# A change to a kernel

A Trainium2 kernel in raw Bass. Each change is traced through the code before it is run; then its result is given, and at the end why.

## The inputs

From the reference program:

~~~python
kernel_name = 'mk_adj_preln_d1_adj_r2_1c3452'
~~~

The reference program's inputs, by name, type and shape:

~~~text
x: float32 [2048, 256]
adj: int32 [2048, 2048]
nodemask: int32 [2048]
L0_gnn_h_target: float32 [2048, 256]
L0_gnn_ln1_scale: float32 [256]
L0_gnn_ln1_bias: float32 [256]
L0_gnn_Wq: float32 [256, 256]
L0_gnn_bq: float32 [256]
L0_gnn_Wk: float32 [256, 256]
L0_gnn_bk: float32 [256]
L0_gnn_Wv: float32 [256, 256]
L0_gnn_bv: float32 [256]
L0_gnn_Wo: float32 [256, 256]
L0_gnn_bo: float32 [256]
L0_gnn_ln2_scale: float32 [256]
L0_gnn_ln2_bias: float32 [256]
L0_gnn_W1: float32 [256, 1024]
L0_gnn_W2: float32 [1024, 256]
~~~

## The kernel

This version passes the check below. Parts that the changes do not touch are left out, as marked.

~~~python
from contextlib import ExitStack
import concourse.bass as bass
from concourse import mybir
F32 = mybir.dt.float32
F32R = mybir.dt.float32r
BF16 = mybir.dt.bfloat16
I32 = mybir.dt.int32
ACT = mybir.ActivationFunctionType
ALU = mybir.AluOpType
AX_X = mybir.AxisListType.X
P = 128
HEADS = 8
HD = 32
# ... lines 14 to 18 left out
LIMIT = 2.0e17
CHUNK = 512
TILES = CHUNK // P
RING = 8
SLOTS = 3
RSQRT_GUESS = 0x5F3759DF
NEWTON = 3
def graph_attention(nc, x, adj, nodemask, h_target, ln1_scale, ln1_bias, Wq, bq, Wk, bk, Wv, bv, Wo, bo,
                    ln2_scale, ln2_bias, W1, W2, out):
    S, D = x.shape
    FF = W1.shape[1]
    NCH = S // CHUNK
    ST = S // P
    DC = D // P
    FC = FF // P
    GROUPS = D // P
    PER = P // HD
    PAIRS = PER // 2
    GT = GROUPS * ST
    NT = NCH * GT
    QSCALE = float(HD) ** -0.5
    LAST = NCH - 1
# ... lines 41 to 51 left out
    out_rows = out.rearrange("(n p) d -> p n d", p=P)
# ... lines 53 to 62 left out
    with ExitStack() as ctx:
        def sb(name, shape, dt, scope=ctx):
            return scope.enter_context(nc.sbuf_tensor(name, shape, dt))
        def sem(name):
            return ctx.enter_context(nc.semaphore(name))
        slot = [ctx.enter_context(nc.psum_tensor(f"slot{i}", [P, 2, CHUNK], F32)) for i in range(SLOTS)]
        acc = ctx.enter_context(nc.psum_tensor("acc", [P, 2, CHUNK], F32))
        slot4 = [s[:].rearrange("p a (b c) -> p (a b) c", c=D) for s in slot]
        acc4 = acc[:].rearrange("p a (b c) -> p (a b) c", c=D)
        VECTORS = (ln1_scale, ln1_bias, bk, bq, ln2_scale, ln2_bias, bv)
        NV = DC * len(VECTORS) + ST
        ident = sb("ident", [P, P], F32)
        ones = sb("ones", [P, HD], F32)
        vec_rows = sb("vec_rows", [NV, P], F32)
        columns = sb("columns", [P, NV], F32)
        gamma1, beta1, kbias, qbias_raw, gamma2_col, beta2_col, bv_col = (
# ... lines 79 to 85 stand in the diff
        second_t = sb("second_t", [P, TILES, 2], F32)
# ... lines 87 to 93 left out
        largest = sb("largest", [P, 2 * NCH], F32)
        largest_all = sb("largest_all", [P, 1], F32)
        largest_one = sb("largest_one", [1, 1], F32)
        flag = sb("flag", [1, 1], I32)
# ... lines 98 to 105 stand in the diff
        with ExitStack() as late:
            yT_hi = sb("yT_hi", [P, DC, CHUNK], F32R, late)
            yT_lo = sb("yT_lo", [P, DC, CHUNK], F32R, late)
        maskT = sb("maskT", [P, 2, ST, CHUNK], BF16)
        att = ctx.enter_context(ExitStack())
        with ExitStack() as late:
# ... lines 112 to 118 stand in the diff
        k_lo = sb("k_lo", [P, GROUPS, S], F32R, att)
        V = sb("V", [P, ST, D], F32, att)
        with ExitStack() as late:
            w1_hi = sb("w1_hi", [P, DC, FF], F32R, late)
# ... lines 123 to 128 stand in the diff
        q_hi_last = sb("q_hi_last", [P, GROUPS, CHUNK], F32R, att)
        q_lo_last = sb("q_lo_last", [P, GROUPS, CHUNK], F32R, att)
        with ExitStack() as early:
            xs = sb("xs", [P, ST, D], F32, early)
# ... lines 133 to 138 left out
        with ExitStack() as slow:
# ... lines 140 to 147 left out
            slow_w1 = sb("slow_w1", [P, DC, FF], F32, slow)
            slow_w2 = sb("slow_w2", [P, FC, D], F32, slow)
            slow_x = sb("slow_x", [P, D], F32, slow)
            slow_y = sb("slow_y", [P, D], F32, slow)
# ... lines 152 to 157 stand in the diff
        sums_wide = sb("sums_wide", [P, CHUNK], F32, att)
        raw = maskT[:, (LAST - 1) % 2].rearrange("p i t -> p (i t)").bitcast(F32)
# ... lines 160 to 168 stand in the diff
        wv_in = sem("wv_in")
# ... lines 170 to 173 left out
        columns_made = sem("columns_made")
        node_row_in = sem("node_row_in")
        made = sem("made")
# ... lines 177 to 199 left out
        q_lo_out = sem("q_lo_out")
# ... lines 201 to 213 stand in the diff
        mask_made = sem("mask_made")
        scored = sem("scored")
        masked = sem("masked")
# ... lines 217 to 226 left out
        largest_made = sem("largest_made")
# ... lines 228 to 230 left out
        last_divided = sem("last_divided")
# ... lines 232 to 238 stand in the diff
        w2_lo_made = sem("w2_lo_made")
        attended = sem("attended")
# ... lines 241 to 247 stand in the diff
        gelu_hi = sem("gelu_hi")
# ... lines 249 to 256 stand in the diff
        flag_made = sem("flag_made")
        slow_loaded = sem("slow_loaded")
# ... lines 259 to 272 left out
        slow_mixed = sem("slow_mixed")
# ... lines 274 to 280 left out
        gate = {n: sem(f"gate_{n}") for n in ("sp", "pool", "act", "dve", "pe")}
        block = ctx.enter_context(nc.Block())
        def rows_of(c):
            return slice(c * TILES, (c + 1) * TILES)
# ... lines 285 to 292 left out
        def row_vector(v):
            return v.rearrange("(o d) -> o d", o=1).to_broadcast([P, D])
        def load_flag(engine, name):
# ... lines 296 to 301 stand in the diff
        TARGET = TARGET_A + 5
        LN2 = 2 * TILES + 3 + 3 * NEWTON + TILES
        SLOW_MIX = 8 + 3 * NEWTON + 5
        UG = PAIRS * ST
        UC = PAIRS * GT
        @block.sync
        def _(sp):
            def turn_mask(c, t):
# ... lines 310 to 316 stand in the diff
                if n:
# ... lines 318 to 341 left out
            for c in range(2):
                sp.dma_start(xs[:, rows_of(c), :], x_rows[:, rows_of(c), :]).then_inc(x_in[c], 16)
            sp.dma_start(wk[:], Wk.rearrange("(c p) n -> p c n", p=P)).then_inc(wk_in, 16)
            sp.dma_start(xs[:, rows_of(2), :], x_rows[:, rows_of(2), :]).then_inc(x_in[2], 16)
            sp.dma_start(wv[:], Wv.rearrange("(c p) n -> p c n", p=P)).then_inc(wv_in, 16)
# ... lines 347 to 361 stand in the diff
            sp.dma_start(ht_saved, htn[:]).then_inc(ht_kept, 16)
            turn_mask(1, 0)
            turn_mask(1, 1)
            sp.wait_ge(k_lo_out, GROUPS * NCH)
# ... lines 366 to 391 left out
            store_sums(LAST, 1)
            pack_sums(LAST)
            sp.wait_ge(used, NT)
            sp.wait_ge(kept, 16 * 3)
# ... lines 396 to 416 stand in the diff
                    sp.sem_inc(gate["sp"], 1)
                    sp.wait_ge(slow_summed, j + 1)
                    sp.sem_inc(gate["sp"], 1)
                    for dst, src in ((slow_q_hi, q_hi_saved), (slow_q_lo, q_lo_saved)):
# ... lines 421 to 426 left out
                    sp.sem_inc(gate["sp"], 1)
# ... lines 428 to 431 left out
        def _(pool):
# ... lines 433 to 465 left out
            def divide(c, g):
                pool.wait_ge(inverses_in, 16 * GROUPS * (c + 1))
                pool.wait_ge(context_out, GROUPS * c + g + 1)
                cc = context[:, g, cols_of(c)]
                nc.gpsimd.tensor_tensor(cc, cc, inverse[:, g, :], ALU.mult).then_inc(divided, 1)
# ... lines 471 to 483 left out
            for c in range(NCH):
                for g in range(GROUPS):
                    for i in ADDED[1:]:
                        for pair in range(PAIRS):
                            add_up(c, g, i, pair)
                        n = c + 1 + g
                        if i in (ADDED[4], ADDED[6]) and n < NCH and (c or g):
# ... lines 491 to 532 stand in the diff
                    pool.dma_start(slow_adj[:].rearrange("p a s -> p (a s)"),
                                   adj_rows[bass.ds(j, 1)].rearrange("o p s -> (o p) s")).then_inc(slow_adj_in, 16)
        @block.scalar
        def _(act):
# ... lines 537 to 592 left out
            normalise_source(0)
# ... lines 594 to 599 stand in the diff
            rectify(3)
# ... lines 601 to 625 left out
            target_root(3)
# ... lines 627 to 635 stand in the diff
                act.wait_ge(masked, u + 1)
                p = probs[:, u % RING]
                nc.scalar.activation(p, p, ACT.Exp).then_inc(exped, 1)
            def evacuate_context(G):
                c, g = G // GROUPS, G % GROUPS
                act.wait_ge(context_done, G + 1)
                nc.scalar.copy(context[:, g, cols_of(c)], acc[:, 0, :]).then_inc(context_out, 1)
            def evacuate_sums(G):
                act.wait_ge(closed, G + 1)
# ... lines 645 to 708 stand in the diff
                with act.Fori(0, ST) as j:
                    for h in range(HEADS):
                        act.wait_ge(slow_maxed, j * (2 * HEADS) + 2 * h + 2)
                        nc.scalar.activation(row, row, ACT.Exp, bias=slow_max[:, 1:2]).then_inc(slow_exped, 1)
# ... lines 713 to 729 left out
        def _(dve):
# ... lines 731 to 803 left out
            def queries_lo(c):
                hi, lo = queries_at(c)
                for g in range(GROUPS):
                    dve.wait_ge(q_hi_out, GROUPS * c + g + 1)
                    nc.vector.scalar_tensor_tensor(out=lo[:, g, :], in0=(acc if c == 0 else slot[1 + c % 2])[:, g, :],
                                                   scalar=qbias[:, g:g + 1], in1=hi[:, g, :].bitcast(F32),
                                                   op0=ALU.add, op1=ALU.subtract).then_inc(q_lo_out, 1)
            def test_mask(t):
# ... lines 812 to 817 stand in the diff
            centre(1)
            dve.wait_ge(columns_made, 1)
            nc.vector.tensor_scalar(nodes[:], columns[:, NV - ST:NV], 1.0, None, ALU.is_equal).then_inc(nodes_made, 1)
# ... lines 821 to 839 left out
            source_affine(2)
# ... lines 841 to 846 stand in the diff
            target_scale(1)
# ... lines 848 to 857 left out
            queries_lo(1)
# ... lines 859 to 870 stand in the diff
                nc.vector.reciprocal(sums[:], sums[:]).then_inc(inverted, 1)
                dve.wait_ge(inverted, c + 1)
                nc.vector.tensor_reduce(largest[:, 2 * c + 1:2 * c + 2], sums[:], AX_X, ALU.max
                                        ).then_inc(largest_made, 1)
            def mask(u):
# ... lines 876 to 882 left out
                if u >= RING:
                    previous = (u - RING) // PAIRS
                    dve.wait_ge(used, previous + 1)
                    if place(previous)[2] in ADDED:
                        dve.wait_ge(added, added_through(previous, u % PAIRS))
                m = maskT[:, c % 2, i:i + 1, :].to_broadcast([P, 2, CHUNK])
                nc.vector.scalar_tensor_tensor(out=probs[:, u % RING], in0=m, scalar=MASKED if c else CEILING,
# ... lines 890 to 908 stand in the diff
                nc.vector.tensor_scalar(va, second[:, :, 1:2], EPS, None, ALU.add).then_inc(norm_y, 1)
                dve.wait_ge(norm_y, done + 1)
                nc.vector.tensor_scalar(rs.bitcast(I32), va.bitcast(I32), 1, None, ALU.arith_shift_right
                                        ).then_inc(norm_y, 1)
                dve.wait_ge(norm_y, done + 2)
                nc.vector.tensor_scalar(rs.bitcast(I32), rs.bitcast(I32), -1, RSQRT_GUESS, ALU.mult, ALU.add
                                        ).then_inc(norm_y, 1)
                dve.wait_ge(norm_y, done + 3)
                for k in range(NEWTON):
                    nc.vector.tensor_tensor(ne, rs, rs, ALU.mult).then_inc(norm_y, 1)
                    dve.wait_ge(norm_y, done + 4 + 3 * k)
                    nc.vector.scalar_tensor_tensor(out=ne, in0=va, scalar=-0.5, in1=ne, op0=ALU.mult, op1=ALU.mult
                                                   ).then_inc(norm_y, 1)
                    dve.wait_ge(norm_y, done + 5 + 3 * k)
                    nc.vector.scalar_tensor_tensor(out=rs, in0=ne, scalar=1.5, in1=rs, op0=ALU.add, op1=ALU.mult
                                                   ).then_inc(norm_y, 1)
                    dve.wait_ge(norm_y, done + 6 + 3 * k)
            def y_apply(c):
                for t in range(TILES):
                    y = htn[:, c * TILES + t, :]
# ... lines 929 to 990 stand in the diff
# ... lines 991 to 1040 left out
                    for k in range(NEWTON):
# ... lines 1042 to 1046 left out
                        nc.vector.scalar_tensor_tensor(out=sr, in0=sn, scalar=1.5, in1=sr, op0=ALU.add, op1=ALU.mult
                                                      ).then_inc(slow_mixed, 1)
                        dve.wait_ge(slow_mixed, base + 11 + 3 * k)
# ... lines 1050 to 1058 stand in the diff
                    dve.wait_ge(slow_stored, j * 16 + 16)
                    dve.sem_inc(gate["dve"], 1)
                    nc.vector.tensor_tensor(slow_result[:], y, slow_x[:], ALU.add).then_inc(slow_mixed, 1)
# ... lines 1062 to 1065 left out
        def _(pe):
            def turn(dst, src, t0, signal):
                for t in range(TILES):
                    for d in range(DC):
                        mm = pe.transpose(dst[:, d, t * P:(t + 1) * P], src[:, t0 + t, d * P:(d + 1) * P], ident[:])
                mm.then_inc(signal, 1)
            def turn_source(c):
# ... lines 1073 to 1075 left out
                turn(slot[0], xs, c * TILES, x_turned)
# ... lines 1077 to 1083 stand in the diff
                    pe.wait_ge(t_affine, DC * c)
                turn(acc if c == 0 else slot[0], htn, c * TILES, t_turned)
            def project(dst, w, hT, signal):
                for g in range(GROUPS):
                    for d in range(DC):
                        mm = pe.matmul(dst[:, g, :], w[:, d, g * P:(g + 1) * P], hT[:, d, :],
# ... lines 1090 to 1108 left out
            def queries(c):
# ... lines 1110 to 1112 left out
                elif c == 1:
                    pe.wait_ge(v_out, NCH)
                elif c == 2:
                    pe.wait_ge(k_lo_out, GROUPS * NCH)
# ... lines 1117 to 1122 stand in the diff
            pe.transpose(acc[:, 0, 0:NV], vec_rows[:], ident[0:NV, 0:NV]).then_inc(columns_turned, 1)
# ... lines 1124 to 1126 left out
            values(0)
# ... lines 1128 to 1133 stand in the diff
            keys(3)
# ... lines 1135 to 1139 left out
            queries(1)
# ... lines 1141 to 1159 stand in the diff
                    pe.wait_ge(t_affine, DC * NCH)
                    pe.wait_ge(q_lo_out, GROUPS * LAST)
                    pe.wait_ge(k_lo_out, GROUPS * NCH)
# ... lines 1163 to 1168 left out
                for n, (keys_part, queries_part) in enumerate(((k_hi, hi), (k_lo, hi), (k_hi, lo))):
                    for j in range(PER):
                        head = slice(HD * j, HD * j + HD)
                        mm = pe.matmul(slot[(PAIRS * k + j // 2) % SLOTS][:, j % 2, :],
                                       keys_part[head, g, i * P:(i + 1) * P], queries_part[head, g, :],
                                       start=(n == 0), stop=(n == 2), tile_position=(HD * j, 0))
                mm.then_inc(scored, 1)
            def weigh(k):
                c, g, i = place(k)
# ... lines 1178 to 1184 stand in the diff
                for j in range(PER):
                    h = g * PER + j
                    mm = pe.matmul(acc[HD * j:HD * j + HD, 0, :], V[:, i, h * HD:(h + 1) * HD],
# ... lines 1188 to 1193 left out
            def sum_weights(k):
                c, g, i = place(k)
                G = c * GROUPS + g
# ... lines 1197 to 1204 stand in the diff
                mm.then_inc(used, 1)
            def close(G):
                pe.wait_ge(added, OPS * (G + 1))
                for j in range(PER):
                    mm = pe.matmul(acc[HD * j:HD * j + HD, 1, :], ones[:], added_up[:, j // 2, j % 2, :],
# ... lines 1210 to 1226 stand in the diff
                    pe.wait_ge(last_divided, GROUPS)
                for t in range(TILES):
                    at = c * CHUNK + t * P
                    for d in range(DC):
                        mm = pe.matmul(dst[:, t, :], context[:, d, at:at + P], wo[:, d, :],
# ... lines 1232 to 1238 stand in the diff
                    scores(k + 2)
                if k == NT - 2:
                    attend(0)
# ... lines 1242 to 1245 left out
                    close(k // ST)
# ... lines 1247 to 1262 stand in the diff
                    for d in range(DC):
                        dst = slot[f % 2][:, f // 2 % 2, :]
                        pe.matmul(dst, w1_hi[:, d, fs], yT_hi[:, d, :], start=(d == 0), stop=False)
# ... lines 1266 to 1289 stand in the diff
                    turn_y(c + 1)
# ... lines 1291 to 1304 stand in the diff
                    pe.wait_ge(slow_q_in, j * 32 + 32)
# ... lines 1306 to 1368 left out
~~~

## The check

Each version is built for the chip and then run in the instruction-level simulator with its race detector on. The run must end, and the outputs must be finite and agree with the reference within bounds. A version can fail by a data race, a semaphore race, a deadlock, NaN or inf, wrong values, a read of memory that it has not written, or a refusal by the build. The simulator fills memory that was never written with NaN and refuses most reads of bytes that still belong to an earlier tile.

## Change 1, to the kernel above

~~~diff
--- before.py
+++ after.py
@@ -79,7 +79,7 @@
             columns[:, DC * n:DC * n + DC] for n in range(len(VECTORS)))
         nodes = sb("nodes", [P, ST], F32)
         qbias = sb("qbias", [P, GROUPS], F32)
-        hidden_bias = sb("hidden_bias", [P, FC], F32)
+        warm = sb("warm", [P, 1], F32)
         stats = sb("stats", [P, TILES, 6], F32)
         moments = sb("moments", [P, ST, 2], F32)
         second = sb("second", [P, TILES, 2], F32)
@@ -98,8 +98,6 @@
         sums = sb("sums", [P, PACK], F32)
         wo = sb("wo", [P, DC, D], F32)
         gamma1_row = sb("gamma1_row", [P, D], F32)
-        gamma2_row = sb("gamma2_row", [P, D], F32)
-        beta2_row = sb("beta2_row", [P, D], F32)
         rest_row = sb("rest_row", [P, D], F32)
         inverse = sb("inverse", [P, GROUPS, CHUNK], F32)
         htn = sb("htn", [P, ST, D], F32)
@@ -112,7 +110,7 @@
             g_hi = sb("g_hi", [P, FC, CHUNK], F32R, late)
             g_lo = sb("g_lo", [P, FC, CHUNK], F32R, late)
             xr = sb("xr", [P, TILES, D], F32, late)
-            xy = sb("xy", [P, TILES, D], F32, late)
+            out_T = sb("out_T", [P, DC, CHUNK], F32, late)
             g_full = sb("g_full", [P, 2, CHUNK], F32, late)
             result = sb("result", [P, TILES, D], F32, late)
         k_hi = sb("k_hi", [P, GROUPS, S], F32R, att)
@@ -123,6 +121,7 @@
             w1_lo = sb("w1_lo", [P, DC, FF], F32R, late)
             w2_hi = sb("w2_hi", [P, FC, D], F32R, late)
             w2_lo = sb("w2_lo", [P, FC, D], F32R, late)
+            yT = [sb(f"yT{i}", [P, DC, CHUNK], F32, late) for i in range(2)]
         q_hi = sb("q_hi", [P, GROUPS, EARLY], F32R, att)
         q_lo = sb("q_lo", [P, GROUPS, EARLY], F32R, att)
         adj_raw = sb("adj_raw", [P, 2, S], BF16, att)
@@ -152,6 +151,8 @@
             slow_yT = sb("slow_yT", [P, DC, P], F32, slow)
             slow_hidden = sb("slow_hidden", [P, FC, P], F32, slow)
             slow_result = sb("slow_result", [P, D], F32, slow)
+            slow_gamma = sb("slow_gamma", [P, D], F32, slow)
+            slow_beta = sb("slow_beta", [P, D], F32, slow)
         context = sb("context", [P, GROUPS, S], F32, att)
         probs = sb("probs", [P, RING, 2, CHUNK], F32, att)
         added_up = sb("added_up", [P, PAIRS, 2, CHUNK], F32, att)
@@ -160,9 +161,8 @@
         w1_raw = raw[:, 0:DC * FF].rearrange("p (c n) -> p c n", c=DC)
         w2_raw = raw[:, DC * FF:DC * FF + FC * D].rearrange("p (f d) -> p f d", f=FC)
         first = maskT[:, 1].rearrange("p i t -> p (i t)").bitcast(F32)
-        w1_first = first[:, 0:DC * FF].rearrange("p (c n) -> p c n", c=DC)
-        bv_wide = first[:, DC * FF:DC * FF + DC * P].rearrange("p (c n) -> p c n", c=DC)
-        bo_row = first[:, DC * FF + DC * P:DC * FF + DC * P + D]
+        bv_wide = first[:, 0:DC * P].rearrange("p (c n) -> p c n", c=DC)
+        bo_row = first[:, DC * P:DC * P + D]
         x_in = [sem(f"x_in{c}") for c in range(NCH)]
         ht_in = [sem(f"ht_in{c}") for c in range(NCH)]
         wk_in = sem("wk_in")
@@ -201,13 +201,11 @@
         ht_kept = sem("ht_kept")
         q_kept = sem("q_kept")
         kept = sem("kept")
-        w1_first_in = sem("w1_first_in")
         wo_in = sem("wo_in")
         rows_in = sem("rows_in")
         bv_spread = sem("bv_spread")
         rest_projected = sem("rest_projected")
         rest_made = sem("rest_made")
-        hidden_made = sem("hidden_made")
         adj_in = [sem("adj_in_even"), sem("adj_in_odd")]
         mask_turned = [sem("mask_turned_even"), sem("mask_turned_odd")]
         mask_tested = sem("mask_tested")
@@ -232,7 +230,6 @@
         residual = sem("residual")
         w1_in = sem("w1_in")
         w2_in = sem("w2_in")
-        w1_scaled = sem("w1_scaled")
         w1_hi_made = sem("w1_hi_made")
         w1_lo_made = sem("w1_lo_made")
         w2_hi_made = sem("w2_hi_made")
@@ -241,7 +238,7 @@
         mixed = sem("mixed")
         norm_y = sem("norm_y")
         y_turned = sem("y_turned")
-        y_hi_out = sem("y_hi_out")
+        y_out = sem("y_out")
         y_lo_out = sem("y_lo_out")
         widened = sem("widened")
         gelu_full = sem("gelu_full")
@@ -249,8 +246,9 @@
         gelu_lo = sem("gelu_lo")
         narrowed = sem("narrowed")
         x_again = sem("x_again")
-        y_scaled = sem("y_scaled")
-        xy_made = sem("xy_made")
+        joined = sem("joined")
+        out_turned = sem("out_turned")
+        warmed = sem("warmed")
         summed = sem("summed")
         stored = sem("stored")
         largest_turned = sem("largest_turned")
@@ -296,6 +294,7 @@
             engine.wait_ge(flag_made, 2)
             engine.sem_inc(gate[name], 1)
             return engine.value_load(flag[0:1, 0:1], min_val=0, max_val=1)
+        ATTENDED = {0: (1, slot4[1]), 2: (2, slot4[0]), 1: (3, acc4), 3: (4, slot4[2])}
         SECOND_A = 2 * TILES + 2
         SECOND = SECOND_A + 6
         TARGET_A = 2 * TILES + 1
@@ -310,7 +309,6 @@
                 n = c * TILES + t
                 sp.wait_ge(adj_in[n % 2], 16 * (n // 2 + 1))
                 if c == 1 and t == 0:
-                    sp.wait_ge(rest_projected, 1)
                     sp.wait_ge(rest_made, 2)
                 if c >= 2 and t == 0:
                     sp.wait_ge(masked, UC * (c - 1))
@@ -347,15 +345,13 @@
             sp.dma_start(xs[:, rows_of(3), :], x_rows[:, rows_of(3), :]).then_inc(x_in[3], 16)
             sp.dma_start(htn[:, rows_of(0), :], ht_rows[:, rows_of(0), :]).then_inc(ht_in[0], 16)
             sp.dma_start(wq[:], Wq.rearrange("(c p) n -> p c n", p=P)).then_inc(wq_in, 16)
+            sp.dma_start(wo[:], Wo.rearrange("(c p) n -> p c n", p=P)).then_inc(wo_in, 16)
+            for dst, src in ((rest_row[:], ln1_bias), (bo_row, bo), (gamma1_row[:], ln1_scale)):
+                sp.dma_start(dst, row_vector(src)).then_inc(rows_in, 16)
             turn_mask(0, 0)
             for c in range(1, NCH):
                 sp.dma_start(htn[:, rows_of(c), :], ht_rows[:, rows_of(c), :]).then_inc(ht_in[c], 16)
             turn_mask(0, 1)
-            sp.dma_start(w1_first, W1.rearrange("(c p) n -> p c n", p=P)).then_inc(w1_first_in, 16)
-            sp.dma_start(wo[:], Wo.rearrange("(c p) n -> p c n", p=P)).then_inc(wo_in, 16)
-            for dst, src in ((gamma1_row[:], ln1_scale), (rest_row[:], ln1_bias), (bo_row, bo),
-                             (gamma2_row[:], ln2_scale), (beta2_row[:], ln2_bias)):
-                sp.dma_start(dst, row_vector(src)).then_inc(rows_in, 16)
             turn_mask(0, 2)
             turn_mask(0, 3)
             sp.wait_ge(normed_t, ST)
@@ -396,21 +392,24 @@
             sp.dma_start(xr[:], x_rows[:, rows_of(0), :]).then_inc(x_again, 16)
             spread_inverse(LAST)
             for c in range(NCH):
+                for half in range(2):
+                    ts = slice(half * TILES // 2, (half + 1) * TILES // 2)
+                    sp.wait_ge(summed, TILES * c + (half + 1) * TILES // 2)
+                    sp.dma_start(out_rows[:, rows_of(c), :][:, ts, :], result[:, ts, :]).then_inc(stored, 16)
                 if c < LAST:
-                    sp.wait_ge(xy_made, c + 1)
                     sp.dma_start(xr[:], x_rows[:, rows_of(c + 1), :]).then_inc(x_again, 16)
-                sp.wait_ge(summed, TILES * (c + 1))
-                sp.dma_start(out_rows[:, rows_of(c), :], result[:]).then_inc(stored, 16)
             sp.wait_ge(ht_kept, 16)
             sp.wait_ge(q_kept, 16 * 4)
             general = load_flag(sp, "sp")
-            sp.wait_ge(stored, 16 * NCH)
+            sp.wait_ge(stored, 32 * NCH)
             with sp.If(general):
                 for dst, src in ((k_hi, k_hi_saved), (k_lo, k_lo_saved)):
                     sp.dma_start(dst[:].bitcast(F32), src).then_inc(slow_loaded, 16)
                 sp.dma_start(V[:], v_saved).then_inc(slow_loaded, 16)
                 sp.dma_start(slow_w1[:], W1.rearrange("(c p) n -> p c n", p=P)).then_inc(slow_loaded, 16)
                 sp.dma_start(slow_w2[:], W2.rearrange("(f p) n -> p f n", p=P)).then_inc(slow_loaded, 16)
+                sp.dma_start(slow_gamma[:], row_vector(ln2_scale)).then_inc(slow_loaded, 16)
+                sp.dma_start(slow_beta[:], row_vector(ln2_bias)).then_inc(slow_loaded, 16)
                 sp.sem_inc(slow_stored, 16)
                 with sp.Fori(0, ST) as j:
                     sp.wait_ge(slow_scored, j * HEADS + 1)
@@ -491,42 +490,24 @@
                             load_adj(n, 2 - 2 * g + (i == ADDED[6]))
                         elif i in (ADDED[4], ADDED[6]) and c == 0 and g == 0:
                             load_adj(1, 2 + (i == ADDED[6]))
-                    if c:
+                    if c and c < LAST:
                         divide(c - 1, g)
                     if c < LAST:
                         make_residual(c, g)
                     elif g == 0:
+                        divide(c - 1, 0)
+                        divide(c - 1, 1)
                         pool.wait_ge(w1_hi_made, 1)
                         nc.gpsimd.tensor_tensor(w1_lo[:], w1_raw, w1_hi[:].bitcast(F32), ALU.subtract
                                                 ).then_inc(w1_lo_made, 1)
-                    else:
-                        pool.wait_ge(w2_hi_made, 1)
-                        nc.gpsimd.tensor_tensor(w2_lo[:], w2_raw, w2_hi[:].bitcast(F32), ALU.subtract
-                                                ).then_inc(w2_lo_made, 1)
-            def finish_y(c):
-                y = htn[:, rows_of(c), :]
-                pool.wait_ge(norm_y, LN2 * (c + 1))
-                pool.wait_ge(y_turned, c + 1)
-                nc.gpsimd.tensor_tensor(y, y, gamma2_row[:, None, :].to_broadcast(wide), ALU.mult
-                                        ).then_inc(y_scaled, 1)
-                pool.wait_ge(y_scaled, 3 * c + 1)
-                nc.gpsimd.tensor_tensor(y, y, beta2_row[:, None, :].to_broadcast(wide), ALU.add
-                                        ).then_inc(y_scaled, 1)
-                pool.wait_ge(y_scaled, 3 * c + 2)
-                nc.gpsimd.tensor_tensor(y, y, nodes[:, rows_of(c)][:, :, None].to_broadcast(wide), ALU.mult
-                                        ).then_inc(y_scaled, 1)
-                if c:
-                    pool.wait_ge(summed, TILES * c)
-                pool.wait_ge(x_again, 16 * (c + 1))
-                pool.wait_ge(y_scaled, 3 * c + 3)
-                nc.gpsimd.tensor_tensor(xy[:], xr[:], y, ALU.add).then_inc(xy_made, 1)
+            pool.wait_ge(y_lo_out, DC)
+            pool.wait_ge(w2_hi_made, 1)
+            nc.gpsimd.tensor_tensor(w2_lo[:], w2_raw, w2_hi[:].bitcast(F32), ALU.subtract).then_inc(w2_lo_made, 1)
             make_residual(LAST, 0)
             make_residual(LAST, 1)
-            for c in range(NCH):
-                finish_y(c)
             general = load_flag(pool, "pool")
             with pool.If(general):
-                pool.wait_ge(slow_loaded, 16 * 5)
+                pool.wait_ge(slow_loaded, 16 * 7)
                 with pool.Fori(0, ST) as j:
                     pool.wait_ge(slow_masked, j * (PAIRS * HEADS) + 1)
                     pool.sem_inc(gate["pool"], 1)
@@ -594,6 +575,10 @@
             source_root(1)
             normalise_source(1)
             act.wait_ge(columns_made, 1)
+            act.wait_ge(made, 3)
+            for d in range(DC):
+                nc.scalar.activation(bv_wide[:, d, :], ident[:], ACT.Identity, bias=bv_col[:, d:d + 1], scale=0.0
+                                     ).then_inc(bv_spread, 1)
             keys_hi(0, [0])
             rectify(2)
             keys_hi(0, [1])
@@ -627,9 +612,6 @@
             normalise_target(3)
             queries_hi(1)
             target_affine(3)
-            for d in range(DC):
-                nc.scalar.activation(bv_wide[:, d, :], ident[:], ACT.Identity, bias=bv_col[:, d:d + 1], scale=0.0
-                                     ).then_inc(bv_spread, 1)
             queries_hi(2)
             queries_hi(3)
             def exponentials(u):
@@ -645,64 +627,59 @@
                 if G:
                     act.wait_ge(sums_stored, 16 * G)
                 nc.scalar.activation(sums_wide[:], acc[:, 1, :], ACT.Copy, bias=FLOOR).then_inc(sums_out, 1)
-            def weights(step):
+            def split_weights(step):
                 if step == 0:
                     act.wait_ge(w1_in, 16)
                     act.wait_ge(scored, GT * LAST)
                     act.wait_ge(q_kept, 16 * 4)
-                    for d in range(DC):
-                        nc.scalar.activation(w1_raw[:, d, :], w1_raw[:, d, :], ACT.Copy, scale=gamma2_col[:, d:d + 1]
-                                             ).then_inc(w1_scaled, 1)
-                elif step == 1:
-                    act.wait_ge(w1_scaled, DC)
                     nc.scalar.copy(w1_hi[:], w1_raw).then_inc(w1_hi_made, 1)
-                elif step == 2:
+                else:
                     act.wait_ge(w2_in, 16)
                     nc.scalar.copy(w2_hi[:], w2_raw).then_inc(w2_hi_made, 1)
             SIDE = {20: 0, 26: 1, 46: 2, 52: 3}
             for u in range(PAIRS * NT):
                 exponentials(u)
-                if u == 1:
-                    act.wait_ge(rest_projected, 1)
-                    nc.scalar.copy(hidden_bias[:], acc[:, 0, 0:FC]).then_inc(hidden_made, 1)
                 if u % UG == 0 and u:
                     evacuate_context(u // UG - 1)
                 if u % UG == 2 and u > 2:
                     evacuate_sums(u // UG - 1)
                 if u % UC in SIDE and u // UC < LAST:
                     make_mask(u // UC + 1, SIDE[u % UC])
-                elif u % UC in SIDE:
-                    weights(SIDE[u % UC])
+                elif u in (PAIRS * NT - 36, PAIRS * NT - 18):
+                    split_weights(int(u == PAIRS * NT - 18))
             evacuate_context(NCH * GROUPS - 1)
             evacuate_sums(NCH * GROUPS - 1)
-            def y_hi(c):
+            def y_affine(c):
                 act.wait_ge(y_turned, c + 1)
                 if c == 0:
                     act.wait_ge(w1_lo_made, 1)
                     act.wait_ge(kept, 16 * 3)
-                nc.scalar.copy(yT_hi[:], slot[2][:]).then_inc(y_hi_out, 1)
+                if c >= 2:
+                    act.wait_ge(joined, DC * (c - 1))
+                for d in range(DC):
+                    for dst in (yT_hi, yT[c % 2]):
+                        nc.scalar.activation(dst[:, d, :], slot[2][:, d, :], ACT.Identity, bias=beta2_col[:, d:d + 1],
+                                             scale=gamma2_col[:, d:d + 1]).then_inc(y_out, 1)
             def gelu(c):
+                if c:
+                    act.wait_ge(narrowed, DC * c)
                 for f in range(FC):
                     n = c * FC + f
                     act.wait_ge(widened, n + 1)
                     if n >= 2:
                         act.wait_ge(gelu_lo, n - 1)
-                    if c:
-                        act.wait_ge(narrowed, c)
                     h = slot[f % 2][:, f // 2 % 2, :]
-                    nc.scalar.activation(g_full[:, f % 2, :], h, ACT.Gelu_apprx_tanh, bias=hidden_bias[:, f:f + 1]
-                                         ).then_inc(gelu_full, 1)
-                    nc.scalar.activation(g_hi[:, f, :], h, ACT.Gelu_apprx_tanh, bias=hidden_bias[:, f:f + 1]
-                                         ).then_inc(gelu_hi, 1)
-            y_hi(0)
-            act.wait_ge(hidden_made, 1)
+                    nc.scalar.activation(g_full[:, f % 2, :], h, ACT.Gelu_apprx_tanh).then_inc(gelu_full, 1)
+                    nc.scalar.activation(g_hi[:, f, :], h, ACT.Gelu_apprx_tanh).then_inc(gelu_hi, 1)
+            nc.scalar.activation(warm[:], columns[:, 0:1], ACT.Gelu_apprx_tanh).then_inc(warmed, 1)
+            y_affine(0)
             for c in range(NCH):
                 gelu(c)
                 if c < LAST:
-                    y_hi(c + 1)
+                    y_affine(c + 1)
             general = load_flag(act, "act")
             with act.If(general):
-                act.wait_ge(slow_loaded, 16 * 5)
+                act.wait_ge(slow_loaded, 16 * 7)
                 act.sem_inc(slow_copied, 1)
                 act.sem_inc(slow_out, 1)
                 row = logits[:].rearrange("p a s -> p (a s)")
@@ -812,6 +789,12 @@
                 dve.wait_ge(mask_turned[t % 2], 16 * (t // 2 + 1))
                 m = maskT[:, 0, :, t * P:(t + 1) * P]
                 nc.vector.tensor_scalar(m, m, 0.0, MASKED, ALU.is_equal, ALU.mult).then_inc(mask_tested, 1)
+            def add_rest():
+                dve.wait_ge(rows_in, 16 * 3)
+                nc.vector.tensor_tensor(rest_row[:], rest_row[:], bo_row, ALU.add).then_inc(rest_made, 1)
+                dve.wait_ge(rest_made, 1)
+                dve.wait_ge(rest_projected, 1)
+                nc.vector.tensor_tensor(rest_row[:], rest_row[:], acc[:, 1, 0:D], ALU.add).then_inc(rest_made, 1)
             centre(0)
             dve.wait_ge(columns_turned, 1)
             nc.vector.tensor_copy(columns[:], acc[:, 0, 0:NV]).then_inc(columns_made, 1)
@@ -841,6 +824,7 @@
             mask_beta(3)
             target_stats(0)
             target_scale(0)
+            add_rest()
             keys_lo(2)
             source_affine(3)
             target_stats(1)
@@ -859,12 +843,6 @@
             test_mask(3)
             queries_lo(2)
             queries_lo(3)
-            def add_rest():
-                dve.wait_ge(rows_in, 16 * 5)
-                nc.vector.tensor_tensor(rest_row[:], rest_row[:], bo_row, ALU.add).then_inc(rest_made, 1)
-                dve.wait_ge(rest_made, 1)
-                dve.wait_ge(rest_projected, 1)
-                nc.vector.tensor_tensor(rest_row[:], rest_row[:], acc[:, 1, 0:D], ALU.add).then_inc(rest_made, 1)
             def invert(c):
                 dve.wait_ge(sums_in, 16 * (c + 1))
                 nc.vector.tensor_reduce(largest[:, 2 * c:2 * c + 1], sums[:], AX_X, ALU.max).then_inc(largest_made, 1)
@@ -890,19 +868,17 @@
                                                in1=slot[u % SLOTS][:], op0=ALU.add, op1=ALU.min).then_inc(masked, 1)
             for u in range(PAIRS * NT):
                 mask(u)
-                if u == 1:
-                    add_rest()
                 if u >= UC and u % UC == 10:
                     invert(u // UC - 1)
             def add_residual(c):
-                dve.wait_ge(attended, c + 1)
+                n, src = ATTENDED[c]
+                dve.wait_ge(attended, n)
                 dve.wait_ge(residual, 2 * c + 2)
                 y = htn[:, rows_of(c), :]
-                src = slot4[1] if c == 0 else acc4 if c == 1 else slot4[2]
                 nc.vector.tensor_tensor(y, src, y, ALU.add).then_inc(mixed, 1)
-                dve.wait_ge(mixed, c + 1)
             va, ne, rs = spread[:, 0:TILES, :], newton[:], rstd[:, 0:TILES, :]
             def y_stats(c):
+                dve.wait_ge(mixed, ATTENDED[c][0])
                 row_stats(htn, c * TILES, second, 0, norm_y, c * LN2)
             def y_root(c):
                 done = c * LN2 + 2 * TILES
@@ -929,62 +905,82 @@
                     nc.vector.tensor_scalar(y, y, second[:, t, 0:1], rs[:, t, :], ALU.subtract, ALU.mult
                                             ).then_inc(norm_y, 1)
             def turned_y_lo(c):
-                dve.wait_ge(y_hi_out, c + 1)
-                nc.vector.tensor_tensor(yT_lo[:], slot[2][:], yT_hi[:].bitcast(F32), ALU.subtract
-                                        ).then_inc(y_lo_out, 1)
+                for d in range(DC):
+                    dve.wait_ge(y_out, 2 * (DC * c + d + 1))
+                    nc.vector.tensor_tensor(yT_lo[:, d, :], yT[c % 2][:, d, :], yT_hi[:, d, :].bitcast(F32),
+                                            ALU.subtract).then_inc(y_lo_out, 1)
             def split_gelu(c, f):
                 dve.wait_ge(gelu_hi, c * FC + f + 1)
                 nc.vector.tensor_tensor(g_lo[:, f, :], g_full[:, f % 2, :], g_hi[:, f, :].bitcast(F32),
                                         ALU.subtract).then_inc(gelu_lo, 1)
+            def join(c):
+                if c:
+                    dve.wait_ge(out_turned, 2 * c)
+                for d in range(DC):
+                    dve.wait_ge(narrowed, DC * c + d + 1)
+                    nc.vector.tensor_tensor(out_T[:, d, :], acc[:, d, :], yT[c % 2][:, d, :], ALU.add
+                                            ).then_inc(joined, 1)
             def finish(c):
-                dve.wait_ge(narrowed, c + 1)
-                dve.wait_ge(xy_made, c + 1)
+                dve.wait_ge(x_again, 16 * (c + 1))
                 if c:
-                    dve.wait_ge(stored, 16 * c)
+                    dve.wait_ge(stored, 32 * c)
                 for t in range(TILES):
                     n = c * TILES + t
+                    dve.wait_ge(out_turned, 2 * c + t // 2 + 1)
                     nc.vector.scalar_tensor_tensor(out=result[:, t, :], in0=acc4[:, t, :], scalar=nodes[:, n:n + 1],
-                                                   in1=xy[:, t, :], op0=ALU.mult, op1=ALU.add).then_inc(summed, 1)
+                                                   in1=xr[:, t, :], op0=ALU.mult, op1=ALU.add).then_inc(summed, 1)
             def divide_last():
                 dve.wait_ge(inverses_in, 16 * GROUPS * NCH)
                 dve.wait_ge(context_out, GROUPS * NCH)
                 for g in range(GROUPS):
                     cc = context[:, g, cols_of(LAST)]
                     nc.vector.tensor_tensor(cc, cc, inverse[:, g, :], ALU.mult).then_inc(last_divided, 1)
+            def find_largest():
+                dve.wait_ge(largest_made, 2 * NCH)
+                nc.vector.tensor_reduce(largest_all[:], largest[:], AX_X, ALU.max).then_inc(largest_made, 1)
+            def make_flag():
+                dve.wait_ge(largest_turned, 1)
+                nc.vector.tensor_reduce(largest_one[:], slot[2][0:1, 0, 0:P], AX_X, ALU.max).then_inc(flag_made, 1)
+                dve.wait_ge(flag_made, 1)
+                nc.vector.tensor_scalar(flag[:], largest_one[:], LIMIT, None, ALU.is_gt).then_inc(flag_made, 1)
             add_residual(0)
             y_stats(0)
             y_root(0)
             y_apply(0)
+            add_residual(2)
             turned_y_lo(0)
-            between = {0: lambda: y_root(1), 1: lambda: y_apply(1), 2: lambda: invert(LAST)}
             add_residual(1)
             y_stats(1)
             for c in range(NCH):
                 for f in range(FC):
                     split_gelu(c, f)
-                    if c == 0 and f in between:
-                        between[f]()
+                    if c == 0 and f == 0:
+                        y_root(1)
+                    elif c == 0 and f == 1:
+                        y_apply(1)
+                    elif c == 0 and f == 2:
+                        invert(LAST)
+                    elif c and f == 1:
+                        finish(c - 1)
                 if c < LAST:
                     turned_y_lo(c + 1)
                 if c == 0:
                     divide_last()
                 if c + 2 < NCH:
-                    add_residual(c + 2)
                     y_stats(c + 2)
                     y_root(c + 2)
                     y_apply(c + 2)
-                if c == LAST:
-                    dve.wait_ge(largest_turned, 1)
-                    nc.vector.tensor_reduce(largest_one[:], slot[2][0:1, 0, 0:P], AX_X, ALU.max).then_inc(flag_made, 1)
-                    dve.wait_ge(flag_made, 1)
-                    nc.vector.tensor_scalar(flag[:], largest_one[:], LIMIT, None, ALU.is_gt).then_inc(flag_made, 1)
-                if c == 2:
-                    dve.wait_ge(largest_made, 2 * NCH)
-                    nc.vector.tensor_reduce(largest_all[:], largest[:], AX_X, ALU.max).then_inc(largest_made, 1)
-                finish(c)
+                elif c == 2:
+                    find_largest()
+                else:
+                    make_flag()
+                join(c)
+                if c == 0:
+                    add_residual(LAST)
+            finish(LAST)
             general = load_flag(dve, "dve")
             with dve.If(general):
-                dve.wait_ge(slow_loaded, 16 * 5)
+                dve.wait_ge(slow_loaded, 16 * 7)
                 dve.sem_inc(slow_masked, 1)
                 dve.sem_inc(slow_summed, 1)
                 with dve.Fori(0, ST) as j:
@@ -1050,9 +1046,9 @@
                     nc.vector.tensor_scalar(y, y, second[:, 0, 0:1], sr, ALU.subtract, ALU.mult
                                            ).then_inc(slow_mixed, 1)
                     dve.wait_ge(slow_mixed, base + 9 + 3 * NEWTON)
-                    nc.vector.tensor_tensor(y, y, gamma2_row[:], ALU.mult).then_inc(slow_mixed, 1)
+                    nc.vector.tensor_tensor(y, y, slow_gamma[:], ALU.mult).then_inc(slow_mixed, 1)
                     dve.wait_ge(slow_mixed, base + 10 + 3 * NEWTON)
-                    nc.vector.tensor_tensor(y, y, beta2_row[:], ALU.add).then_inc(slow_mixed, 1)
+                    nc.vector.tensor_tensor(y, y, slow_beta[:], ALU.add).then_inc(slow_mixed, 1)
                     dve.wait_ge(slow_mixed, base + 11 + 3 * NEWTON)
                     nc.vector.tensor_scalar(y, y, nodes[:, bass.ds(j, 1)], None, ALU.mult).then_inc(slow_mixed, 1)
                     dve.wait_ge(slow_mixed, base + 12 + 3 * NEWTON)
@@ -1077,7 +1073,7 @@
             def turn_target(c):
                 pe.wait_ge(normed_t, TILES * (c + 1))
                 if c == 0:
-                    pe.wait_ge(columns_made, 1)
+                    pe.wait_ge(rest_made, 2)
                 elif c == 1:
                     pe.wait_ge(x_affine, DC * NCH)
                 else:
@@ -1117,6 +1113,12 @@
                 else:
                     pe.wait_ge(q_lo_out, GROUPS * (c - 1))
                 project(acc if c == 0 else slot[1 + c % 2], wq, hsT[c % 2], q_projected)
+            def project_rest():
+                pe.wait_ge(wo_in, 16)
+                pe.wait_ge(bv_spread, DC)
+                for d in range(DC):
+                    mm = pe.matmul(acc[:, 1, 0:D], bv_wide[:, d, :], wo[:, d, :], start=(d == 0), stop=(d == DC - 1))
+                mm.then_inc(rest_projected, 1)
             pe.wait_ge(made, 3)
             pe.wait_ge(vectors_in, 16 * len(VECTORS))
             pe.wait_ge(nodes_in, 16)
@@ -1128,6 +1130,7 @@
             keys(1)
             turn_source(2)
             values(1)
+            project_rest()
             keys(2)
             turn_source(3)
             values(2)
@@ -1141,19 +1144,6 @@
             turn_target(3)
             queries(2)
             queries(3)
-            def project_rest():
-                pe.wait_ge(q_lo_out, GROUPS)
-                pe.wait_ge(w1_first_in, 16)
-                pe.wait_ge(columns_made, 1)
-                for f in range(FC):
-                    for d in range(DC):
-                        pe.matmul(acc[:, 0, f:f + 1], w1_first[:, d, f * P:(f + 1) * P], beta2_col[:, d:d + 1],
-                                  start=(d == 0), stop=(d == DC - 1))
-                pe.wait_ge(wo_in, 16)
-                pe.wait_ge(bv_spread, DC)
-                for d in range(DC):
-                    mm = pe.matmul(acc[:, 1, 0:D], bv_wide[:, d, :], wo[:, d, :], start=(d == 0), stop=(d == DC - 1))
-                mm.then_inc(rest_projected, 1)
             def scores(k):
                 c, g, i = place(k)
                 if k == 0:
@@ -1178,7 +1168,6 @@
                 G = c * GROUPS + g
                 pe.wait_ge(exped, PAIRS * (k + 1))
                 if k == 0:
-                    pe.wait_ge(hidden_made, 1)
                     pe.wait_ge(v_out, NCH)
                 elif i == 0:
                     pe.wait_ge(context_out, G)
@@ -1197,8 +1186,6 @@
                 first = i == TAKEN[0]
                 if first and G:
                     pe.wait_ge(sums_out, G)
-                elif first:
-                    pe.wait_ge(rest_made, 2)
                 for j in range(PER):
                     mm = pe.matmul(acc[HD * j:HD * j + HD, 1, :], ones[:],
                                    probs[:, (PAIRS * k + j // 2) % RING, j % 2, :], start=first, stop=False)
@@ -1210,17 +1197,16 @@
                                    start=False, stop=True)
                 mm.then_inc(closed, 1)
             def attend(c):
+                dst = ATTENDED[c][1]
                 if c == 0:
                     pe.wait_ge(masked, PAIRS * NT - 2)
-                    pe.wait_ge(wo_in, 16)
-                    dst = slot4[1]
                 elif c == 1:
                     pe.wait_ge(context_out, NCH * GROUPS)
                     pe.wait_ge(sums_out, NCH * GROUPS)
-                    dst = acc4
+                elif c == 2:
+                    pe.wait_ge(masked, PAIRS * NT)
                 else:
-                    pe.wait_ge(y_lo_out, c)
-                    dst = slot4[2]
+                    pe.wait_ge(y_out, 4 * DC)
                 if c < LAST:
                     pe.wait_ge(divided, GROUPS * (c + 1))
                 else:
@@ -1232,7 +1218,6 @@
                                        start=(d == 0), stop=(d == DC - 1))
                 mm.then_inc(attended, 1)
             scores(0)
-            project_rest()
             scores(1)
             for k in range(NT):
                 if k + 2 < NT:
@@ -1247,16 +1232,18 @@
             def turn_y(c):
                 pe.wait_ge(norm_y, LN2 * (c + 1))
                 if c:
-                    pe.wait_ge(y_lo_out, c)
-                else:
-                    pe.wait_ge(masked, PAIRS * NT)
+                    pe.wait_ge(y_out, 2 * DC * c)
+                if c == 2:
+                    pe.wait_ge(mixed, ATTENDED[LAST][0])
                 turn(slot[2], htn, c * TILES, y_turned)
             def widen(c):
-                pe.wait_ge(y_lo_out, c + 1)
+                pe.wait_ge(y_lo_out, DC * (c + 1))
                 if c == 0:
                     pe.wait_ge(w1_lo_made, 1)
-                    pe.wait_ge(mixed, 1)
+                    pe.wait_ge(mixed, 2)
                 for f in range(FC):
+                    if c and f == 2:
+                        turn_out(c - 1)
                     if c or f >= 4:
                         pe.wait_ge(gelu_hi, c * FC + f - 3)
                     fs = slice(f * P, (f + 1) * P)
@@ -1266,24 +1253,31 @@
                         pe.matmul(dst, w1_hi[:, d, fs], yT_lo[:, d, :], start=False, stop=False)
                         mm = pe.matmul(dst, w1_lo[:, d, fs], yT_hi[:, d, :], start=False, stop=(d == DC - 1))
                     mm.then_inc(widened, 1)
-            def narrow(c, t):
-                if t == 0 and c == 0:
+            def narrow(c):
+                if c == 0:
                     pe.wait_ge(w2_lo_made, 1)
-                    pe.wait_ge(mixed, 2)
-                elif t == 0:
+                    pe.wait_ge(mixed, ATTENDED[1][0])
+                else:
                     pe.wait_ge(summed, TILES * c)
-                ts = slice(t * P, (t + 1) * P)
                 for f in range(FC):
-                    if t == 0:
-                        pe.wait_ge(gelu_lo, c * FC + f + 1)
-                    dst = acc4[:, t, :]
-                    pe.matmul(dst, g_hi[:, f, ts], w2_hi[:, f, :], start=(f == 0), stop=False)
-                    pe.matmul(dst, g_hi[:, f, ts], w2_lo[:, f, :], start=False, stop=False)
-                    mm = pe.matmul(dst, g_lo[:, f, ts], w2_hi[:, f, :], start=False, stop=(f == FC - 1))
-                if t == TILES - 1:
-                    mm.then_inc(narrowed, 1)
+                    pe.wait_ge(gelu_lo, c * FC + f + 1)
+                    for d in range(DC):
+                        ds, dst = slice(d * P, (d + 1) * P), acc[:, d, :]
+                        pe.matmul(dst, w2_hi[:, f, ds], g_hi[:, f, :], start=(f == 0), stop=False)
+                        pe.matmul(dst, w2_hi[:, f, ds], g_lo[:, f, :], start=False, stop=False)
+                        mm = pe.matmul(dst, w2_lo[:, f, ds], g_hi[:, f, :], start=False, stop=(f == FC - 1))
+                        if f == FC - 1:
+                            mm.then_inc(narrowed, 1)
+            def turn_out(c):
+                pe.wait_ge(joined, DC * (c + 1))
+                for t in range(TILES):
+                    for d in range(DC):
+                        mm = pe.transpose(acc4[:, t, d * P:(d + 1) * P], out_T[:, d, t * P:(t + 1) * P], ident[:])
+                    if t % 2:
+                        mm.then_inc(out_turned, 1)
+            attend(2)
+            turn_y(0)
             attend(1)
-            turn_y(0)
             for c in range(NCH):
                 widen(c)
                 if c < LAST:
@@ -1291,14 +1285,13 @@
                 else:
                     pe.wait_ge(largest_made, 2 * NCH + 1)
                     pe.transpose(slot[2][0:1, 0, 0:P], largest_all[:], ident[:]).then_inc(largest_turned, 1)
-                narrow(c, 0)
-                if c + 2 < NCH:
-                    attend(c + 2)
-                for t in range(1, TILES):
-                    narrow(c, t)
+                narrow(c)
+                if c == 0:
+                    attend(LAST)
+            turn_out(LAST)
             general = load_flag(pe, "pe")
             with pe.If(general):
-                pe.wait_ge(slow_loaded, 16 * 5)
+                pe.wait_ge(slow_loaded, 16 * 7)
                 pe.sem_inc(slow_scored, 1)
                 pe.sem_inc(slow_turned, 1)
                 with pe.Fori(0, ST) as j:
~~~

### Trace

1. The hunks in order.
- SBUF: `hidden_bias` out, `warm` in. `gamma2_row` and `beta2_row` out. `xy` becomes `out_T`. `yT0`/`yT1` join the weight overlay. `slow_gamma` and `slow_beta` join the slow overlay. `bv_wide` and `bo_row` move to the head of `maskT[:, 1]`.
- Semaphores: `w1_first_in`, `hidden_made`, `w1_scaled`, `y_hi_out`, `y_scaled`, `xy_made` out; `y_out`, `joined`, `out_turned`, `warmed` in. Table `ATTENDED` is new.
- sp: `wo` and three rows load earlier, output is stored in halves, slow loads become 7.
- pool: both chunk 2 divides sit at c=3, g=0; `w2_lo` moves after the loop; `finish_y` goes.
- act: `bv_wide` made early, weight splits at fixed u, `y_affine`, `gelu` without bias.
- dve: `add_rest` early, residual order 0, 2, 1, 3, `join`, `finish`, slow gamma/beta.
- pe: `project_rest` early, new `attend` order, transposed `narrow`, `turn_out`.

2. Shapes. Four `ATTENDED` entries give NCH=4, S=2048; `slot4` with four tiles gives D=256, DC=2, GROUPS=2, PAIRS=2, ST=16, NT=128, UG=32, UC=64. `w1_raw` plus `w2_raw` must fit 16 KiB, so FF is at most 1024. At FF=1024, FC=8, and LN2=8+3+9+4=24.

3. Does an overlay grow into live data? Weights are 4 x 8 KiB, plus `yT` 2 x 4 KiB, which makes 40 KiB. Above them lie `q_hi` and `q_lo`, `adj_raw` 8 KiB, and the last queries 4+4 KiB. EARLY is on a left-out line; three early chunks give 12+12 KiB, so `yT0` falls on `q_hi_last` and `yT1` on `q_lo_last`. `y_affine(0)` follows `y_turned`, which PE signals after every score; act also waited `q_kept, 16 * 4` in `split_weights(0)`. Both old uses are ended. `out_T` has the size of `xy`, over V. Its writer `join` follows `y_out`, and act waited `kept, 16 * 3` before that. Closed.

4. Does `yT_hi` or `yT_lo` spoil raw weights? They cover the first 8 KiB of `maskT[:, 0]`, where `w1_raw` lies; `act.wait_ge(w1_lo_made, 1)` precedes `y_affine(0)`. `w2_raw` begins at 8 KiB with FF=1024, so the late pool read is not touched.

5. Early rest. sp issues `wo` and rows after `wq`, before `turn_mask(0, 0)`. Act waits `columns_made` and `made, 3` before reading `bv_col` and `ident`. PE waits `wo_in` and `bv_spread, DC`, and writes `acc[:, 1, 0:D]`. DVE waits all three rows (48), then `rest_projected`, reads and raises `rest_made` to 2. `turn_target(0)`, the next printed user of acc, now waits `rest_made, 2`. The removed `rest_projected` wait in `turn_mask` is implied by `rest_made, 2`. No cycle shows: `target_scale(0)` precedes `add_rest`, and `project_rest` precedes `turn_target(0)`. Bodies of `keys` and `values` are left out; the old `turn_target(0)` waited only for the column reader of acc.

6. Removed `hidden_made` at k=0: who orders weigh(0) after the reads of acc by queries 0? The k=0 score setup keeps `pe.wait_ge(q_lo_out, GROUPS * LAST)`, and q_lo follows q_hi. That closes it, also for the removed `rest_made` in `sum_weights`.

7. Pool and weights. u=220 is 192+28, u=238 is 192+46; the first is not in SIDE, the second falls through since u//UC=3, giving steps 0 and 1. Pool waits `w1_hi_made` only after all g=0 adds, so act can reach 220. Divides run (0,0),(0,1) at c=1, chunk 1 at c=2, chunk 2 at c=3: divided reaches 6. `w2_lo` waits y_lo_out 2; that needs w1_lo, attend(0), residual 0 and attend(2), all independent of it. `make_residual(LAST)` follows and is needed only at attended 4. No cycle.

8. Attend order on PE: 0 (k=126), 2, 1, 3, matching 1, 2, 3, 4; DVE residual order is the same. attend(0) waits masked 254, covering slot 1's last u=253. attend(2) waits 256, covering slot 0's u=255 and slot 2's u=254 for `turn_y(0)`. attend(1) waits both evacuations of acc. widen(0) waits mixed 2, freeing slots 0 and 1. narrow(0) waits mixed 3, freeing acc.

9. Slot 2. `turn_y(1)` waits y_out 4. attend(3) waits y_out 8, so `y_affine(1)` is over. `turn_y(2)` waits y_out 8 and mixed 4; `turn_y(3)` waits 12. The last transpose comes after widen(3), which waits y_lo_out 8 and thus y_out 16. DVE reaches `add_residual(3)` after join(0), needing only narrow(0) and attend(3) besides Pool's `residual` 8. `last_divided` is raised before join(0). No deadlock.

10. Acc in the new pipeline. narrow writes d=0 in one bank and d=1 in the other, with a start for each; the two open groups are in different banks. The Trainium skill's PSUM page says a first matmul clears bits over its own 2 KiB bank, so interleaving does not disturb them. join(0) reads bank 0 at narrowed 1 while PE ends in bank 1. `turn_out` waits joined 2(c+1); tiles 0, 1 fill bank 0, tiles 2, 3 bank 1, and finish waits 2c+1 then 2c+2. narrow(c) waits summed 4c. The bank sharing is ordered throughout.

11. First, middle and last trips. c=1: PE widens f=0, 1, then turn_out(0) finds joined=2; DVE splits f=0, 1, then finish(0) waits x_again 16 and out_turned 1. c=2: `y_affine(2)` waits joined 2, so `yT[0]` is free after join(0); gelu(2) waits narrowed 4. c=3: `y_affine(3)` waits joined 4; find_largest at DVE c=2 raises 9, then the transpose and make_flag run. finish(3) waits x_again 64, stored 96, out_turned 7 and 8. `yT_hi` is rewritten only after `y_turned`, issued behind the previous widen; PE matmuls complete in program order by the skill's TensorE page.

12. Store and reload. Halves wait summed 4c+2 and 4c+4; the xr reload comes after 4c+4. stored gains 32 per chunk, and no further store can be issued before finish(c), so `stored, 32 * c` is exact.

13. Arithmetic. Hidden is W1 applied to gamma*n+beta, replacing scaled W1 plus folded beta. Output is (narrow + y)*node + x, which equals the old x + y*node + narrow*node. `narrow` uses `w2_hi[:, f, ds]` as stationary: out is [d, token], the layout of `yT`; `turn_out` returns it to rows. DVE operands hold at most one PSUM input each.

14. Slow path. Loads count 2+1+2+2=7, as the four printed waits say. The added 2 KiB lies under the context, probs, added_up and sums_wide extent (16+32+8+2 KiB); part of the slow list is left out. Loads come after all stores, hence after the old readers.

15. Weighing. No fault follows from the printed lines. The riskiest new access is the reuse of acc by narrow, join, turn_out and finish, closed by `pe.wait_ge(joined, DC * (c + 1))` and `pe.wait_ge(summed, TILES * c)`; the second is the `yT` overlay, closed by `q_kept` and `y_turned`. Residual doubt rests on left-out users of acc and on EARLY. The forecast is a pass.

Verdict before the run: it passes the check (chance of passing: 84 in 100).

### Result

The version passed the check. It also gave the right result on a Trainium2 chip.

## Why change 1 passed

A near version deadlocked:

~~~text
DeadlockException: Deadlock detected!
simulate(): machine quiescent with 23 timeline(s) still parked — deadlock:
  core 0 I-1517: parked on SemWait { wait: SyncWait { sync_type: semaphore, id: 182, ant_name: Some("y_turned"), wait_mode: sem_ge_imm, wait_value: Some(3), wait_reg: None }, receive_overhead_ns: 4 }
  core 0 I-187: parked on SemWait { wait: SyncWait { sync_type: semaphore, id: 194, ant_name: Some("summed"), wait_mode: sem_ge_imm, wait_value: Some(6), wait_reg: None }, receive_overhead_ns: 0 }
[cut]
~~~

From that version to this one:

~~~diff
--- before.py
+++ after.py
@@ -961,10 +961,10 @@
                     elif c == 0 and f == 2:
                         invert(LAST)
+                    elif c and f == 1:
+                        finish(c - 1)
                 if c < LAST:
                     turned_y_lo(c + 1)
                 if c == 0:
                     divide_last()
-                elif c == 1:
-                    add_residual(3)
                 if c + 2 < NCH:
                     y_stats(c + 2)
@@ -976,5 +976,7 @@
                     make_flag()
                 join(c)
-                finish(c)
+                if c == 0:
+                    add_residual(LAST)
+            finish(LAST)
             general = load_flag(dve, "dve")
             with dve.If(general):
~~~

The place most easily broken is the last residual's position in the DVE order. `turn_y(2)` on PE overwrites `slot[2]`, where `attend(LAST)` left its result, so it waits `mixed` 4.

In the near version `add_residual(3)` stood in iteration c=1 behind `turned_y_lo(c + 1)`, that is `turned_y_lo(2)`. That call waits `y_out` 10, which `y_affine(2)` on act raises after `y_turned` 3, which `turn_y(2)` raises only after `mixed` 4. `mixed` 4 comes from the residual behind the blocked call: a closed cycle.

The message fits. `I-1517` waiting `y_turned` 3 is likely act in `y_affine(2)`. `I-187` waiting `summed` 6 is likely sp's first half store of chunk 1. It had passed `summed` 4, so `finish(0)` had completed; the old place of `finish(c)` does not start this cycle. Whether either edit alone would pass is not run.

Here `if c == 0: add_residual(LAST)` follows `join(0)`. It needs `attended` 4 and `residual` 8. PE issues `attend(LAST)` right after `narrow(0)`, and `divide_last()` precedes `join(0)`, so `mixed` reaches 4 before DVE enters `turned_y_lo(2)`. The rule comes from the code: an engine's in-order stream must raise a count before it blocks on anything depending on that count. The chip result was also right.

The trace in hindsight. Step 9 decided it: `turn_y(2)` waits `mixed` 4, and "DVE reaches `add_residual(3)` after join(0), needing only narrow(0) and attend(3)". That is the ordering the near version lacked. 

Steps 10 to 12 correctly close the handover of `acc` and the halved stores. Step 3 rested on EARLY, and step 5 on the left-out bodies of `keys` and `values`. Step 14 rested on a partly left-out slow list. The passing run settles the doubt about `acc` for the simulator, and the right chip output agrees. Whether the run entered the slow branch is not shown, so the new `slow_gamma` and `slow_beta` reads rest on the code.

To carry over. When residuals and transposes that share a PSUM slot are reordered across engines, follow each wait that frees the slot to the increment, and check that the incrementing engine does not first block on a result of the waiting instruction.
